# A change to a kernel

A Trainium2 kernel in Tile for eight cores. Each change is traced through the code before it is run; then its result is given, and at the end why.

## The inputs

From the reference program:

~~~python
kernel_name = 'mk_seq_preln_d2_jaxref_r8_9f8cfd'
~~~

The reference program's inputs, by name, type and shape, before any split over the cores:

~~~text
L0_attn_x: bfloat16 [4, 512, 256]
L0_attn_q_kernel: bfloat16 [16, 256, 128]
L0_attn_kv_kernel: bfloat16 [2, 8, 256, 128]
L0_attn_out_kernel: bfloat16 [16, 128, 256]
L0_attn_q_norm_scale: bfloat16 [128]
L0_attn_k_norm_scale: bfloat16 [128]
L0_ffn_gate_w: bfloat16 [16, 256]
L0_ffn_w1: bfloat16 [16, 352, 256]
L0_ffn_w2: bfloat16 [16, 256, 176]
L0_ffn_shared_w1: bfloat16 [704, 256]
L0_ffn_shared_w2: bfloat16 [256, 352]
L1_attn_Wq: bfloat16 [256, 256]
L1_attn_Wk: bfloat16 [256, 256]
L1_attn_Wv: bfloat16 [256, 256]
L1_attn_Wo: bfloat16 [256, 256]
L1_attn_bo: bfloat16 [256]
L1_ffn_w1: bfloat16 [1024, 256]
L1_ffn_b1: bfloat16 [1024]
L1_ffn_w2: bfloat16 [256, 1024]
L1_ffn_b2: bfloat16 [256]
~~~

## The kernel

This version passes the check below. Lines that stand in the diff are not repeated here, as marked.

~~~python
import math
import ml_dtypes
import numpy as np
from concourse import bass, mybir
from concourse.libnrt import get_dma_mask_from_physical, logical_to_physical_core_id
BF, F16, F32, I32 = mybir.dt.bfloat16, mybir.dt.float16, mybir.dt.float32, mybir.dt.int32
ACT = mybir.ActivationFunctionType
ALU = mybir.AluOpType
AX = mybir.AxisListType
POOL = mybir.EngineType.Pool
ALL = [list(range(8))]
CORES = ("core_a", "core_b", "hbm")
ATTN_SCALE = 0.08838834764831845
SET_EXP, SET_LN_EXP, SET_GELU = 0, 6, 10
SUM_LO, SUM_HI = 1e-30, 1e30
def input_shard_spec():
    return {
        "L0_attn_x": (("core_a", "core_b"), None, None),
        "L0_attn_q_kernel": ("hbm", None, None),
        "L0_attn_kv_kernel": (None, "hbm", None, None),
        "L0_attn_out_kernel": ("hbm", None, None),
        "L0_ffn_w1": (CORES, None, None),
        "L0_ffn_w2": (CORES, None, None),
        "L1_ffn_w1": (CORES, None),
        "L1_ffn_w2": (None, CORES),
    }
def _const_tables():
    bf = ml_dtypes.bfloat16
    ident = np.eye(128, dtype=np.float32)
    rot = np.zeros((128, 128), np.float32)
    for h in range(64):
        rot[h + 64, h] = -1.0
        rot[h, h + 64] = 1.0
# ... lines 34 to 45 stand in the diff
        f = np.arange(352)
        flat[r].reshape(-1)[:352] = 2 * r + f // 176
    sel = np.zeros((17, 25, 128), np.float32)
    for k, row in enumerate(flat.reshape(24, 128)):
        sel[row, k, np.arange(128)] = 1.0
    sel[16, 24, :] = 1.0
    return big, big16, sel.reshape(17, 25 * 128).astype(bf)
def _peer(arm, rank):
    phys = logical_to_physical_core_id(arm.logical - arm.logical % 8 + rank)
    return dict(
        pid=phys % 8,
        routing_id=arm.pa.rid,
        dma_engine_mask=get_dma_mask_from_physical(arm.pa.phys, phys),
    )
def kernel(tc, ins, outs):
    nc = tc.nc
    ins = {k: v[:] for k, v in ins.items()}
    V, S, G, P, SY = nc.vector, nc.scalar, nc.gpsimd, nc.tensor, nc.sync
    pid = nc.partition_id()
    half = pid % 2
    big_np, big16_np, sel_np = _const_tables()
    big_d = nc.inline_tensor(big_np, name="ktab")
    big16_d = nc.inline_tensor(big16_np, name="ktab16")
    sel_d = nc.inline_tensor(sel_np, name="ksel")
    import contextlib
    with contextlib.ExitStack() as st:
        cp = st.enter_context(tc.sbuf_pool(name="consts", bufs=1))
        def T(shape, dt, name):
            return cp.tile(shape, dt, name=name)
        sp = st.enter_context(tc.sbuf_pool(name="small", bufs=4))
        p0cm = tc.sbuf_pool(name="l0", bufs=1)
        l0p = p0cm.__enter__()
        def T0(shape, dt, name):
            return l0p.tile(shape, dt, name=name)
        def act_table(set_id):
            ld = mybir.InstLoadActFuncSet(name=nc.get_next_instruction_name(), act_func_set_id=set_id, ins=[], outs=[])
            return tc.keep_in_program_order(S.add_instruction(ld))
        act_table(SET_LN_EXP)
        xin = T0([128, 4, 256], BF, "xin")
        xd = ins["L0_attn_x"].rearrange("b t d -> (b t) d")
# ... lines 86 to 94 stand in the diff
        S.dma_start(out=gq[:, 1:2], in_=ins["L0_attn_k_norm_scale"].unsqueeze(1))
        kvd = ins["L0_attn_kv_kernel"]
        wk = T0([128, 4, 2, 128], BF, "wk")
        SY.dma_start(out=wk[:], in_=kvd[0].rearrange("n (p k) h -> p n k h", k=2))
        wq = T0([128, 8, 2, 128], BF, "wq")
        SY.dma_start(out=wq[:], in_=ins["L0_attn_q_kernel"].rearrange("n (p k) h -> p n k h", k=2))
        wv = T0([128, 4, 2, 128], BF, "wv")
        SY.dma_start(out=wv[:], in_=kvd[1].rearrange("n (p k) h -> p n k h", k=2))
        nat1 = T0([128, 2, 3, 256], BF, "nat1")
        for j, p0, p1, e, i0 in ((0, 0, 128, 0, 0), (1, 0, 48, 0, 128), (1, 48, 128, 1, 0), (2, 0, 96, 1, 80)):
            S.dma_start(
                out=nat1[p0:p1, :, j, :],
                in_=ins["L0_ffn_w1"][e].rearrange("(g i) h -> i g h", g=2)[i0 : i0 + p1 - p0],
            )
        sw1 = ins["L0_ffn_shared_w1"].rearrange("(g i) h -> i g h", g=2)
        SY.dma_start(out=nat1[96:128, :, 2, :], in_=sw1[bass.ds(pid * 32, 32)])
        natc = T0([128, 2, 256], BF, "natc")
        S.dma_start(out=natc[0:96], in_=sw1[256:352])
        nat2 = T0([128, 2, 384], BF, "nat2")
        for e in range(2):
            S.dma_start(
                out=nat2[:, :, e * 176 : (e + 1) * 176],
                in_=ins["L0_ffn_w2"][e].rearrange("(k p) i -> p k i", p=128),
            )
        sw2 = ins["L0_ffn_shared_w2"].rearrange("(k p) i -> p k i", p=128)
        SY.dma_start(out=nat2[:, :, 352:384], in_=sw2[:, :, bass.ds(pid * 32, 32)])
        natc2 = T0([128, 2, 96], BF, "natc2")
        S.dma_start(out=natc2[:], in_=sw2[:, :, 256:352])
        f1n = T0([128, 256], BF, "f1n")
        S.dma_start(out=f1n[:], in_=ins["L1_ffn_w1"])
        f2n = T0([128, 2, 128], BF, "f2n")
        S.dma_start(out=f2n[:], in_=ins["L1_ffn_w2"].rearrange("(k p) f -> p k f", p=128))
        gwn = T0([16, 256], BF, "gwn")
        S.dma_start(out=gwn[:], in_=ins["L0_ffn_gate_w"])
        wo = T0([128, 8, 256], BF, "wo")
# ... lines 130 to 159 stand in the diff
            G.tensor_copy(wpad[:, i, :, :, 0:16], l1w[:, i].rearrange("p k (n c) -> p k n c", c=16))
        gqf = T0([128, 2], F32, "gqf")
        V.tensor_copy(gqf[:], gq[:])
        tabs = T0([128, 2, 2, 512], F16, "tabs")
        for i in range(2):
            V.tensor_scalar(tabs[:, i, 0, :], cosT, gqf[:, i : i + 1], None, op0=ALU.mult)
            V.tensor_scalar(tabs[:, i, 1, :], sinT, gqf[:, i : i + 1], None, op0=ALU.mult)
        va = T([128, 4, 4, 129], F16, "va")
# ... lines 168 to 175 stand in the diff
        xnT = T0([128, 2, 512], F16, "xnT")
        qT = T0([128, 8, 512], F16, "qT")
        kT = T0([128, 4, 512], F16, "kT")
        rk = T0([128, 16], F32, "rk")
        PT = T0([128, 4, 4, 2, 256], BF, "PT")
        enc = T0([128, 4, 8, 128], F16, "enc")
        rca = T([128, 32], F32, "rca")
        encT = T0([128, 4, 8, 128], F16, "encT")
        part = T([128, 4, 256], F16, "part")
        prec = T([128, 2, 256], F16, "prec")
        x1 = T([128, 2, 256], F32, "x1")
        x2 = T([128, 2, 256], F32, "x2")
# ... lines 188 to 216 stand in the diff
            return nc.values_load(fl[:], min_val=0, max_val=1)
        with tc.psum_pool(name="ps0", bufs=1, reuse_waits="tile") as ps0, tc.sbuf_pool(name="w0", bufs=3, reuse_waits="tile") as wp:
# ... lines 219 to 225 stand in the diff
                    P.matmul(ps[:], lhsT=w[:, k, :], rhs=xnT[:, k, :], start=k == 0, stop=k == 1)
                qs = wp.tile([128, 512], F16, name="qs")
                S.copy(qs[:], ps[:])
                sq = wp.tile([128, 512], BF, name="sq")
                G.tensor_tensor(sq[:], qs[:], qs[:], op=ALU.mult)
                u = wp.tile([128, 512], F16, name="u")
                V.tensor_tensor(u[:], qs[:], tabs[:, gi, 0, :], op=ALU.mult)
                w_ = wp.tile([128, 512], F16, name="w_")
                V.tensor_tensor(w_[:], qs[:], tabs[:, gi, 1, :], op=ALU.mult)
                rp = pt([128, 512], F32, "rope")
# ... lines 236 to 242 stand in the diff
                for j in range(4):
# ... lines 244 to 249 stand in the diff
                    for k in range(2):
                        blocks.append(nat1[:, g, j, k::2])
            for j in range(3):
                for hh in range(2):
                    blocks.append(nat2[:, hh, 128 * j : 128 * j + 128])
# ... lines 255 to 265 stand in the diff
            for hh in range(2):
                P.transpose(tp[0:96, 4 + hh, :], natc2[:, hh, :], ident)
            for k in range(2):
                P.transpose(tp[:, 6 + k, 0:16], gwn[:, k::2], ident[0:16, 0:16])
# ... lines 270 to 275 stand in the diff
                cc.wait_inc(recv, inc, acquire=[every[:]])
            for j in range(4):
# ... lines 278 to 286 stand in the diff
                        P.matmul(o[:, h, :], lhsT=src(j, h), rhs=va[:, j, g, :], start=j == js[0], stop=j == js[-1])
# ... lines 288 to 293 stand in the diff
                    ss = pt([128, 512], F32, "ssq")
                    P.matmul(ss[:], lhsT=ones_n[:], rhs=sq[:], start=True, stop=True)
                    r = wp.tile([128, 512], F32, name="r")
                    S.activation(r[:], ss[:], ACT.Ln, bias=epst[:, 1:2])
                    S.activation(r[:], r[:], ACT.Exp, scale=-0.5)
                    V.tensor_tensor(qT[:, n, :], rp[:], r[:], op=ALU.mult)
# ... lines 300 to 312 stand in the diff
                negm = T0([128, 256], F32, "negm")
                V.tensor_scalar(negm[:], masks, 1.0, 1e30, op0=ALU.subtract, op1=ALU.mult)
                for t in range(4):
                    for g in range(4):
                        js = [j for j in (t - 1, t) if j >= 0]
                        pts = {}
                        for h in range(2):
                            sm = wp.tile([128, 2, 128], F32, name="sm")
                            for i, j in enumerate(js):
                                m0 = (t - j) * 128
                                sc = pt([128, 128], F32, "sc", 2)
                                P.matmul(sc[:], lhsT=kT[:, g, 128 * j : 128 * j + 128], rhs=qT[:, 2 * g + h, 128 * t : 128 * t + 128], start=True, stop=True)
                                ssb = wp.tile([128, 128], F32, name="ssb")
                                V.scalar_tensor_tensor(ssb[:], sc[:], rk[:, g * 4 + j : g * 4 + j + 1], masks[:, m0 : m0 + 128], op0=ALU.mult, op1=ALU.mult)
                                V.tensor_tensor(ssb[:], ssb[:], negm[:, m0 : m0 + 128], op=ALU.add)
                                st_ = pt([128, 128], F32, "proj", 2)
                                P.transpose(st_[:], ssb[:], identf[:])
                                V.tensor_copy(sm[:, i, :], st_[:])
                            n_ = len(js)
                            mx = sp.tile([128, 1], F32, name="mx")
                            V.tensor_reduce(mx[:], sm[:, 0:n_, :], axis=AX.XY, op=ALU.max, negate=True)
                            pb = wp.tile([128, 2, 128], BF, name="pb")
                            S.activation(pb[:, 0:n_, :], sm[:, 0:n_, :], ACT.Exp, bias=mx[:])
                            for i, j in enumerate(js):
                                st_ = pt([128, 128], BF, "proj", 2)
                                P.transpose(st_[:], pb[:, i, :], ident)
                                pj = wp.tile([128, 128], BF, name="pj", bufs=6)
# ... lines 340 to 354 stand in the diff
                for arm in tc.SwitchCoreId(n=128, engines=[POOL]):
                    rank = arm.logical % 8
                    to = _peer(arm, rank ^ 1)
                    cc.remote_dma(dst[:], src_of(rank), remote_sem=recv, **to)
# ... lines 359 to 379 stand in the diff
                m8 = sp.tile([128, 8], F32, name="m8")
                V.max(m8[:], lgs[:])
                nm = sp.tile([128, 1], F32, name="nm")
                V.tensor_scalar(nm[:], m8[:, 0:1], -1.0, None, op0=ALU.mult)
                ex = sp.tile([128, 16], F32, name="ex")
                S.activation(ex[:], lgs[:], ACT.Exp, bias=nm[:])
                sm = sp.tile([128, 1], F32, name="esum")
                V.tensor_reduce(sm[:], ex[:], axis=AX.X, op=ALU.add)
                V.reciprocal(sm[:], sm[:])
                V.scalar_tensor_tensor(ex[:], lgs[:], m8[:, 5:6], ex[:], op0=ALU.is_ge, op1=ALU.mult)
# ... lines 390 to 396 stand in the diff
                n = 128 if i < 24 else 96
                gu = pt([128, 2, 256], F32, "gu", 3)
                for g in range(2):
                    for k in range(2):
                        if i < 24:
                            c0 = ((j * 2 + g) * 2 + k) * 128
                            w = every[:, r, c0 : c0 + 128]
                        else:
                            w = wc[:, g, k, :]
                        P.matmul(gu[0:n, g, :], lhsT=w, rhs=xmT[:, k, :], start=k == 0, stop=k == 1)
# ... lines 407 to 413 stand in the diff
                V.tensor_tensor(ac[0:n], cb[0:n], hh[0:n], op=ALU.mult)
# ... lines 415 to 479 stand in the diff
                    for t in range(2):
                        s = pt([128, 2, 2, 256], F32, "sc", 3)
                        sf = s[:, 0].rearrange("p a b -> p (a b)")
                        P.matmul(sf, lhsT=q1T[32 * i : 32 * i + 32, hg, 128 * t : 128 * t + 128], rhs=k1T[32 * i : 32 * i + 32, hg, :], start=True, stop=True)
                        mx = sp.tile([128, 1], F32, name="mx")
                        V.tensor_reduce(mx[:], sf, axis=AX.X, op=ALU.max)
                        V.tensor_scalar(mx[:], mx[:], -0.25, None, op0=ALU.mult)
                        pb = wp.tile([128, 512], BF, name="pb1")
                        S.activation(pb[:], sf, ACT.Exp, scale=0.25, bias=mx[:])
                        tp = pt([128, 4, 128], BF, "o1")
                        for jt in range(4):
                            P.transpose(tp[:, jt, :], pb[:, 128 * jt : 128 * jt + 128], ident)
                        pj = wp.tile([128, 4, 128], BF, name="pj1")
                        V.tensor_copy(pj[:], tp[:])
                        o = pt([128, 17], F32, "o0")
                        for jt in range(4):
                            P.matmul(o[:], lhsT=pj[:, jt, :], rhs=v1a[:, jt, n, :], start=jt == 0, stop=jt == 3)
# ... lines 497 to 549 stand in the diff
                rank = arm.logical % 8
                if rank:
                    cc.remote_dma(gath[:, rank], outb[:], remote_sem=recv, **_peer(arm, 0))
                else:
                    cc.wait_entry_barrier(synchronizes=[])
                    me = logical_to_physical_core_id(arm.logical)
                    total = 0
                    for r in range(1, 8):
                        frm = logical_to_physical_core_id(arm.logical - rank + r)
# ... lines 559 to 562 stand in the diff
~~~

## The check

Each version is built for the chip and then run in the instruction-level simulator with its race detector on. The run must end, and the outputs must be finite and agree with the reference within bounds. A version can fail by a data race, a semaphore race, a deadlock, NaN or inf, wrong values, a read of memory that it has not written, or a refusal by the build. The simulator fills memory that was never written with NaN and refuses most reads of bytes that still belong to an earlier tile. Tile gives a tile its slot at its first write; tiles of one tag take their slots in the order in which the code first writes them, while other ready work may be reordered; a deadlock over slots is found when the kernel is built.

## Change 1, to the kernel above

~~~diff
--- before.py
+++ after.py
@@ -34,12 +34,13 @@
     p = np.arange(128)[:, None]
     c = np.arange(128)[None, :]
     masks = np.concatenate([(p <= c), (p > c)], axis=1).astype(np.float32)
+    negm = np.where(masks > 0, 0.0, -1e30).astype(np.float32)
     frac = np.arange(0, 128, 2, dtype=np.float32) / 128
     ts = np.float32(10000.0) ** frac
     ang = (np.arange(512, dtype=np.float32)[None, :] / ts[:, None]).astype(np.float32)
     cos = np.concatenate([np.cos(ang)] * 2, axis=0)
     sin = np.concatenate([np.sin(ang)] * 2, axis=0)
-    big = np.concatenate([ident, rot, masks], axis=1).astype(bf)
+    big = np.concatenate([ident, rot, masks, negm, negm], axis=1).astype(bf)
     big16 = np.concatenate([ident, cos, sin], axis=1).astype(np.float16)
     flat = np.full((8, 3, 128), 16, np.int64)
     for r in range(8):
@@ -86,9 +87,10 @@
         SY.dma_start(out=xin[:], in_=xd.rearrange("(t p) d -> p t d", p=128))
         big16 = T([128, 128 + 1024], F16, "big16")
         SY.dma_start(out=big16[:], in_=big16_d[:, :])
-        big = T([128, 512], BF, "big")
+        big = T([128, 1024], BF, "big")
         SY.dma_start(out=big[:], in_=big_d[:, :])
         ident, rot, masks = big[:, 0:128], big[:, 128:256], big[:, 256:512]
+        negm2 = big[:, 512:1024].rearrange("p (a b) -> p a b", a=2)
         ident16, cosT, sinT = big16[:, 0:128], big16[:, 128:640], big16[:, 640:1152]
         gq = T0([128, 2], BF, "gq")
         S.dma_start(out=gq[:, 0:1], in_=ins["L0_attn_q_norm_scale"].unsqueeze(1))
@@ -130,30 +132,29 @@
         SY.dma_start(out=wo[:], in_=ins["L0_attn_out_kernel"].rearrange("n h d -> h n d"))
         xown = T([128, 2, 256], BF, "xown")
         SY.dma_start(out=xown[:], in_=xd[bass.ds(half * 256, 256)].rearrange("(t p) d -> p t d", p=128))
-        sel = T([17, 25 * 128], BF, "sel")
-        SY.dma_start(out=sel[:], in_=sel_d[:, :])
+        sel = T([128, 25 * 128], BF, "sel")
+        V.memset(sel[:], 0.0)
+        SY.dma_start(out=sel[0:17, :], in_=sel_d[:, :])
         l1w = T([128, 4, 2, 256], BF, "l1w")
         for i, nm in enumerate(("L1_attn_Wq", "L1_attn_Wk", "L1_attn_Wv")):
             SY.dma_start(out=l1w[:, i], in_=ins[nm].rearrange("(p k) c -> p k c", k=2))
         SY.dma_start(out=l1w[:, 3], in_=ins["L1_attn_Wo"].rearrange("(k p) c -> p k c", p=128))
-        brow = T([1, 256 + 1024 + 256], BF, "brow")
-        SY.dma_start(out=brow[:, 0:256], in_=ins["L1_attn_bo"].unsqueeze(0))
-        SY.dma_start(out=brow[:, 256:1280], in_=ins["L1_ffn_b1"].unsqueeze(0))
-        SY.dma_start(out=brow[:, 1280:1536], in_=ins["L1_ffn_b2"].unsqueeze(0))
+        brow = T([128, 1024], BF, "brow")
+        V.memset(brow[:], 0.0)
+        SY.dma_start(out=brow[0:1, :], in_=ins["L1_ffn_b1"].unsqueeze(0))
+        bob2 = T([128, 2, 256], BF, "bob2")
+        SY.dma_start(out=bob2[:, 0, :], in_=ins["L1_attn_bo"].unsqueeze(0).to_broadcast([128, 256]))
+        SY.dma_start(out=bob2[:, 1, :], in_=ins["L1_ffn_b2"].unsqueeze(0).to_broadcast([128, 256]))
         ones_n = T([128, 128], BF, "ones_n")
         G.memset(ones_n[:], 1.0 / 128.0)
-        ones1 = T([1, 256], BF, "ones1")
+        ones1 = T([128, 256], BF, "ones1")
         G.memset(ones1[:], 1.0)
         onesf = T([128, 128], F32, "onesf")
         G.memset(onesf[:], 1.0)
-        mhalf = T([128, 4], F32, "mhalf")
-        G.memset(mhalf[:], -0.5)
         epst = T([128, 4], F32, "epst")
         G.memset(epst[:, 0:1], 1e-5)
         G.memset(epst[:, 1:2], 1e-6)
         G.memset(epst[:, 2:3], math.log(ATTN_SCALE))
-        gath = T([128, 8, 2, 256], BF, "gath")
-        G.memset(gath[:], 0.0)
         wpad = T([128, 2, 2, 16, 32], BF, "wpad")
         G.memset(wpad[:], 0.0)
         for i in range(2):
@@ -168,8 +169,8 @@
         G.memset(va[:, :, :, 128:129], 1.0)
         v1a = T([128, 4, 16, 17], F16, "v1a")
         G.memset(v1a[:, :, :, 16:17], 1.0)
-        every = T([128, 8, 2816], BF, "every")
-        slot = T0([128, 2816], BF, "slot")
+        every = T([128, 8, 2820], BF, "every")
+        slot = T0([128, 2820], BF, "slot")
         wc = T([128, 2, 2, 96], BF, "wc")
         w2c = T([128, 256], BF, "w2c")
         gT = T([128, 2, 16], BF, "gT")
@@ -188,29 +189,31 @@
         x3 = T([128, 2, 256], F32, "x3")
         xlT = T([128, 2, 256], F16, "xlT")
         xpT = T([128, 2, 256], F16, "xpT")
-        def layer_norm(src, ntile, dst, psum, tag, dstT):
-            mv = sp.tile([128, ntile, 2], F32, name="mv", tag=f"mv{ntile}")
-            for t in range(ntile):
-                bs = sp.tile([128, 6], F32, name="bs")
-                V.bn_stats(bs[:], src[:, t, :])
-                V.bn_aggr(mv[:, t, :], bs[:])
-            rs = sp.tile([128, ntile], F32, name="rs", tag=f"rs{ntile}")
-            G.tensor_scalar(rs[:], mv[:, :, 1], 1e-5, None, op0=ALU.add)
-            G.tensor_tensor(rs[:], rs[:], mhalf[:, 0:ntile], op=ALU.pow)
-            for t in range(ntile):
-                V.tensor_scalar(dst[:, t, :], src[:, t, :], mv[:, t, 0:1], rs[:, t : t + 1], op0=ALU.subtract, op1=ALU.mult)
-            pt = psum.tile([128, 2, ntile, 128], F16, name="lnT", tag=tag)
-            for t in range(ntile):
-                for k in range(2):
-                    P.transpose(pt[:, k, t, :], dst[:, t, k::2], ident16)
-            V.tensor_copy(dstT.rearrange("p k (t c) -> p k t c", c=128), pt[:])
-        def unsafe_flag(rcp, n, psum, tag):
+        def layer_norm(src, ntile, dst, psum, tag, dstT, step=1):
+            dT = dstT.rearrange("p k (t c) -> p k t c", c=128)
+            for t0 in range(0, ntile, step):
+                mv = sp.tile([128, step, 2], F32, name="mv", tag=f"mv{step}")
+                for t in range(step):
+                    bs = sp.tile([128, 6], F32, name="bs")
+                    V.bn_stats(bs[:], src[:, t0 + t, :])
+                    V.bn_aggr(mv[:, t, :], bs[:])
+                rs = sp.tile([128, step], F32, name="rs", tag=f"rs{step}")
+                S.activation(rs[:], mv[:, :, 1], ACT.Ln, bias=epst[:, 0:1])
+                S.activation(rs[:], rs[:], ACT.Exp, scale=-0.5)
+                for t in range(step):
+                    V.tensor_scalar(dst[:, t0 + t, :], src[:, t0 + t, :], mv[:, t, 0:1], rs[:, t : t + 1], op0=ALU.subtract, op1=ALU.mult)
+                pt = psum.tile([128, 2, step, 128], F16, name="lnT", tag=tag[(t0 // step) % len(tag)])
+                for t in range(step):
+                    for k in range(2):
+                        P.transpose(pt[:, k, t, :], dst[:, t0 + t, k::2], ident16)
+                V.tensor_copy(dT[:, :, t0 : t0 + step, :], pt[:])
+        def unsafe_flag(rcp, n, psum, tag, bufs=1):
             ok = sp.tile([128, n], F32, name="ok", tag=f"ok{n}")
             V.tensor_scalar(ok[:], rcp, SUM_HI, None, op0=ALU.is_le)
             cnt = sp.tile([128, 1], F32, name="cnt")
             V.scalar_tensor_tensor(ok[:], rcp, SUM_LO, ok[:], op0=ALU.is_ge, op1=ALU.mult)
             V.tensor_reduce(cnt[:], ok[:], axis=AX.X, op=ALU.add)
-            ps = psum.tile([1, 1], F32, name="flg", tag=tag)
+            ps = psum.tile([1, 1], F32, name="flg", tag=tag, bufs=bufs)
             P.matmul(ps[:], lhsT=cnt[:], rhs=onesf[:, 0:1], start=True, stop=True)
             fl = sp.tile([1, 1], I32, name="fl")
             V.tensor_scalar(fl[:], ps[:], 128.0 * n - 0.5, None, op0=ALU.is_lt)
@@ -219,7 +222,7 @@
             def pt(shape, dt, tag, bufs=1):
                 return ps0.tile(shape, dt, name=tag, tag=tag, bufs=bufs)
             xn = T0([128, 4, 256], F16, "xn")
-            layer_norm(xin, 4, xn, ps0, "misc", xnT[:])
+            layer_norm(xin, 4, xn, ps0, ("pv0", "pv1"), xnT[:], step=2)
             def rope_head(w, gi):
                 ps = pt([128, 512], F32, "proj", 2)
                 for k in range(2):
@@ -236,7 +239,7 @@
                 P.matmul(rp[:], lhsT=ident, rhs=u[:], start=True, stop=False)
                 P.matmul(rp[:], lhsT=rot, rhs=w_[:], start=False, stop=True)
                 return sq, rp
-            ssk = pt([128, 16], F32, "misc")
+            ssk = pt([128, 16], F32, "pv0")
             for g in range(4):
                 sq, rp = rope_head(wk[:, g], 1)
                 V.tensor_copy(kT[:, g, :], rp[:])
@@ -244,6 +247,7 @@
                     P.matmul(ssk[:, g * 4 + j : g * 4 + j + 1], lhsT=sq[:, 128 * j : 128 * j + 128], rhs=ones_n[:, 0:1], start=True, stop=True)
             S.activation(rk[:], ssk[:], ACT.Ln, bias=epst[:, 1:2])
             S.activation(rk[:], rk[:], ACT.Exp, scale=-0.5, bias=epst[:, 2:3])
+            ntp = [1]
             blocks = []
             for j in range(3):
                 for g in range(2):
@@ -255,11 +259,12 @@
             blocks += [f1n[:, 0::2], f1n[:, 1::2], f2n[:, 0, :], f2n[:, 1, :]]
             for b0 in range(0, 22, 8):
                 bl = blocks[b0 : b0 + 8]
-                tp = pt([128, 8, 128], BF, "misc")
+                tp = pt([128, 8, 128], BF, f"pv{ntp[0] % 2}")
+                ntp[0] += 1
                 for i, b in enumerate(bl):
                     P.transpose(tp[:, i, :], b, ident)
                 V.tensor_copy(slot[:, b0 * 128 : (b0 + len(bl)) * 128], tp[:, 0 : len(bl), :].rearrange("p a b -> p (a b)"))
-            tp = pt([128, 8, 128], BF, "misc")
+            tp = pt([128, 8, 128], BF, f"pv{ntp[0] % 2}")
             for g in range(2):
                 for k in range(2):
                     P.transpose(tp[:, g * 2 + k, 0:96], natc[0:96, g, k::2], ident[0:96, 0:96])
@@ -270,6 +275,9 @@
             V.tensor_copy(wc[:].rearrange("p g k c -> p (g k) c"), tp[:, 0:4, 0:96])
             V.tensor_copy(w2c[0:96, :], tp[0:96, 4:6, :].rearrange("p a b -> p (a b)"))
             V.tensor_copy(gT[:], tp[:, 6:8, 0:16])
+            fa = slot[:, 2816:2820].bitcast(F32)
+            V.tensor_reduce(fa[:, 0:1], f1n[:], axis=AX.X, op=ALU.add, apply_absolute_value=True)
+            V.tensor_reduce(fa[:, 1:2], f2n[:], axis=AX.XY, op=ALU.add, apply_absolute_value=True)
             with tc.collective(replica_groups=ALL, shared_outs=[every[:]], sems=1) as cc:
                 (recv,) = cc.sems
                 inc = cc.remote_dma_broadcast_einops(every[:], slot[:], remote_sem=recv, repeat="R p f -> S p R f")
@@ -278,9 +286,11 @@
                 ps = pt([128, 512], F32, "proj", 2)
                 for k in range(2):
                     P.matmul(ps[:], lhsT=xnT[:, k, 128 * j : 128 * j + 128], rhs=wv[:, :, k, :], start=k == 0, stop=k == 1)
-                V.tensor_copy(va[:, j, :, 0:128], ps[:].rearrange("p (g h) -> p g h", g=4))
+                S.copy(va[:, j, :, 0:128], ps[:].rearrange("p (g h) -> p g h", g=4))
+            npv = [0]
             def pv(t, g, src):
-                o = pt([128, 2, 129], F32, "pv")
+                o = pt([128, 2, 129], F32, f"pv{npv[0] % 2}")
+                npv[0] += 1
                 js = [j for j in (t - 1, t) if j >= 0]
                 for h in range(2):
                     for j in js:
@@ -288,6 +298,20 @@
                 rc = rca[:, t * 8 + 2 * g : t * 8 + 2 * g + 2]
                 V.reciprocal(rc, o[:, :, 128])
                 V.tensor_tensor(enc[:, t, 2 * g : 2 * g + 2, :], o[:, :, 0:128], rc.unsqueeze(2).to_broadcast([128, 2, 128]), op=ALU.mult)
+            partA = T0([128, 4, 256], F32, "partA")
+            def out_half(a):
+                for t in range(4):
+                    et = pt([128, 4, 128], F16, "proj", 2)
+                    for n in range(4):
+                        P.transpose(et[:, n, :], enc[:, t, 4 * a + n, :], ident16)
+                    V.tensor_copy(encT[:, t, 4 * a : 4 * a + 4], et[:])
+                    ops = pt([128, 256], F32, ("rope", "ssq")[t % 2])
+                    for n in range(4 * a, 4 * a + 4):
+                        P.matmul(ops[:], lhsT=encT[:, t, n, :], rhs=wo[:, n, :], start=n == 4 * a, stop=n == 4 * a + 3)
+                    if a == 0:
+                        S.copy(partA[:, t, :], ops[:])
+                    else:
+                        V.tensor_tensor(part[:, t, :], partA[:, t, :], ops[:], op=ALU.add)
             for g in range(4):
                 for n in (2 * g, 2 * g + 1):
                     sq, rp = rope_head(wq[:, n], 0)
@@ -300,13 +324,16 @@
                 for j in range(4):
                     nq = 256 if j < 3 else 128
                     sc = pt([128, 2, 256], F32, "sc", 2)
+                    P.matmul(sc[:, :, 0:nq], lhsT=ident, rhs=negm2[:, :, 0:nq], start=True, stop=False)
                     for h in range(2):
-                        P.matmul(sc[:, h, 0:nq], lhsT=kT[:, g, 128 * j : 128 * j + 128], rhs=qT[:, 2 * g + h, 128 * j : 128 * j + nq], start=True, stop=True)
+                        P.matmul(sc[:, h, 0:nq], lhsT=kT[:, g, 128 * j : 128 * j + 128], rhs=qT[:, 2 * g + h, 128 * j : 128 * j + nq], start=False, stop=h == 1)
                     S.activation(PT[:, g, j, :, 0:nq], sc[:, :, 0:nq], ACT.Exp, scale=rk[:, g * 4 + j : g * 4 + j + 1])
-                    G.tensor_tensor(PT[:, g, j, :, 0:nq], PT[:, g, j, :, 0:nq], masks[:, 0:nq].unsqueeze(1).to_broadcast([128, 2, nq]), op=ALU.mult)
                 for t in range(4):
                     pv(t, g, lambda j, h: PT[:, g, j, h, (t - j) * 128 : (t - j) * 128 + 128])
-            flag = unsafe_flag(rca[:], 32, ps0, "misc")
+                if g == 1:
+                    out_half(0)
+            flag = unsafe_flag(rca[:], 32, ps0, "pv0")
+            out_half(1)
             with tc.If(flag != 0):
                 identf = T0([128, 128], F32, "identf")
                 V.tensor_copy(identf[:], ident)
@@ -340,15 +367,8 @@
                                 V.tensor_copy(pj[:], st_[:])
                                 pts[(j, h)] = pj
                         pv(t, g, lambda j, h: pts[(j, h)][:])
-            for t in range(4):
-                et = pt([128, 8, 128], F16, "proj", 2)
-                for n in range(8):
-                    P.transpose(et[:, n, :], enc[:, t, n, :], ident16)
-                V.tensor_copy(encT[:, t], et[:])
-                ops = pt([128, 256], F32, "rope")
-                for n in range(8):
-                    P.matmul(ops[:], lhsT=encT[:, t, n, :], rhs=wo[:, n, :], start=n == 0, stop=n == 7)
-                S.copy(part[:, t, :], ops[:])
+                out_half(0)
+                out_half(1)
         def pair_exchange(dst, src_of, stream):
             with tc.collective(replica_groups=ALL, shared_outs=[dst[:]], sems=1, stream=stream) as cc:
                 (recv,) = cc.sems
@@ -359,21 +379,23 @@
                     cc.wait_inc(recv, bin(to["dma_engine_mask"]).count("1"), acquire=[dst[:]])
         pair_exchange(prec, lambda rank: part[:, 2 * (1 - rank % 2) : 2 * (1 - rank % 2) + 2, :], "x0")
         V.tensor_tensor(x1[:], part[:, bass.ds(half * 2, 2), :], xown[:], op=ALU.add)
-        V.tensor_tensor(x1[:], x1[:], prec[:], op=ALU.add)
+        for t in range(2):
+            V.tensor_tensor(x1[:, t, :], x1[:, t, :], prec[:, t, :], op=ALU.add)
         p0cm.__exit__(None, None, None)
         with tc.psum_pool(name="ps1", bufs=1, reuse_waits="tile") as ps1, tc.sbuf_pool(name="w1", bufs=3, reuse_waits="tile") as wp:
             def pt(shape, dt, tag, bufs=1):
                 return ps1.tile(shape, dt, name=tag, tag=tag, bufs=bufs)
             xm = T([128, 2, 256], F16, "xm")
             xmT = T([128, 2, 256], F16, "xmT")
-            layer_norm(x1, 2, xm, ps1, "misc", xmT[:])
+            layer_norm(x1, 2, xm, ps1, ("misc",), xmT[:])
             lg = pt([128, 2, 16], F32, "misc")
             for t in range(2):
                 for k in range(2):
                     P.matmul(lg[:, t, :], lhsT=xmT[:, k, 128 * t : 128 * t + 128], rhs=gT[:, k, :], start=k == 0, stop=k == 1)
             comb = T([128, 2, 17], BF, "comb")
             G.memset(comb[:, :, 16:17], 1.0)
-            combT = T([17, 256], BF, "combT")
+            combT = T([128, 256], BF, "combT")
+            G.memset(combT[:], 0.0)
             for t in range(2):
                 lgs = sp.tile([128, 16], F32, name="lgs")
                 V.tensor_copy(lgs[:], lg[:, t, :])
@@ -390,7 +412,7 @@
                 V.tensor_scalar(comb[:, t, 0:16], ex[:], sm[:], None, op0=ALU.mult)
                 ct = pt([17, 128], BF, "misc")
                 P.transpose(ct[:], comb[:, t, :], ident)
-                V.tensor_copy(combT[:, 128 * t : 128 * t + 128], ct[:])
+                V.tensor_copy(combT[0:17, 128 * t : 128 * t + 128], ct[:])
             y = [pt([128, 256], F32, f"y{t}") for t in range(2)]
             for i in range(25):
                 r, j = divmod(i, 3)
@@ -407,7 +429,9 @@
                 cb = pt([128, 256], F32, "cb", 2)
                 P.matmul(cb[0:n], lhsT=sel[:, 128 * i : 128 * i + n], rhs=combT[:], start=True, stop=True)
                 sg = wp.tile([128, 256], BF, name="sg")
-                S.activation(sg[0:n], gu[0:n, 0, :], ACT.Silu)
+                silu = S.activation(sg[0:n], gu[0:n, 0, :], ACT.Silu)
+                if i == 0:
+                    tc.keep_in_program_order(silu)
                 hh = wp.tile([128, 256], BF, name="hh")
                 V.tensor_tensor(hh[0:n], gu[0:n, 1, :], sg[0:n], op=ALU.mult)
                 ac = wp.tile([128, 256], BF, name="ac")
@@ -415,65 +439,131 @@
                 w2 = every[:, r, 1536 + 256 * j : 1792 + 256 * j] if i < 24 else w2c[0:96, :]
                 for t in range(2):
                     P.matmul(y[t][:], lhsT=ac[0:n, 128 * t : 128 * t + 128], rhs=w2, start=i == 0, stop=i == 24)
+            act_table(SET_LN_EXP)
             for t in range(2):
                 V.tensor_tensor(x2[:, t, :], x1[:, t, :], y[t][:], op=ALU.add)
         p2 = st.enter_context(tc.sbuf_pool(name="l1", bufs=1, reuse_waits="tile"))
         def T2(shape, dt, name):
             return p2.tile(shape, dt, name=name)
         fq = T2([128, 2, 8, 256], BF, "fq")
-        fabs = T([128, 2], F32, "fabs")
-        for i in range(2):
-            V.tensor_reduce(fabs[:, i : i + 1], every[:, :, 2304 + 256 * i : 2560 + 256 * i], axis=AX.XY, op=ALU.add, apply_absolute_value=True)
+        gath = T2([128, 8, 2, 256], BF, "gath")
+        G.memset(gath[:], 0.0)
+        fneg = T2([128, 2, 8, 256], BF, "fneg")
+        thr = T([128, 2, 2], F32, "thr")
+        x2b = T([128, 2, 256], F32, "x2b")
+        x3b = T([128, 2, 256], F32, "x3b")
         with tc.psum_pool(name="ps2", bufs=1, reuse_waits="tile") as ps2, tc.sbuf_pool(name="w2", bufs=3, reuse_waits="tile") as wp:
             def pt(shape, dt, tag, bufs=1):
                 return ps2.tile(shape, dt, name=tag, tag=tag, bufs=bufs)
             xl = T([128, 2, 256], F16, "xl")
-            layer_norm(x2, 2, xl, ps2, "o0", xlT[:])
+            layer_norm(x2, 2, xl, ps2, ("o0", "o1"), xlT[:])
             pair_exchange(xpT, lambda rank: xlT[:], "x1")
             q1T = T2([128, 4, 256], F16, "q1T")
             k1T = T2([128, 4, 512], F16, "k1T")
-            for hg in range(0, 4, 2):
-                ps = pt([128, 2, 2, 256], F32, "sc", 3)
-                for a in range(2):
-                    for k in range(2):
-                        P.matmul(ps[:, 0, a, :], lhsT=wpad[:, 0, k, 4 * (hg + a) : 4 * (hg + a) + 4, :], rhs=xlT[:, k, :], start=k == 0, stop=k == 1)
-                V.tensor_copy(q1T[:, hg : hg + 2, :], ps[:, 0])
-            for s, src in ((0, xlT), (1, xpT)):
-                ps = pt([128, 2, 2, 256], F32, "sc", 3)
+            def project(i, src, dst):
+                ps = pt([128, 4, 256], F32, "sc", 3)
                 for hg in range(4):
                     for k in range(2):
-                        P.matmul(ps[:, hg // 2, hg % 2, :], lhsT=wpad[:, 1, k, 4 * hg : 4 * hg + 4, :], rhs=src[:, k, :], start=k == 0, stop=k == 1)
-                V.tensor_copy(k1T[:, :, 256 * s : 256 * s + 256], ps[:].rearrange("p a b c -> p (a b) c"))
-                ps = pt([128, 2, 2, 256], F32, "sc", 3)
+                        P.matmul(ps[:, hg, :], lhsT=wpad[:, i, k, 4 * hg : 4 * hg + 4, :], rhs=src[:, k, :], start=k == 0, stop=k == 1)
+                    if hg == 1:
+                        V.tensor_copy(dst[:, 0:2, :], ps[:, 0:2])
+                S.copy(dst[:, 2:4, :], ps[:, 2:4])
+            def values(s, src):
+                ps = pt([128, 4, 256], F32, "sc", 3)
                 for t in range(2):
                     for k in range(2):
-                        P.matmul(ps[:, 0, t, :], lhsT=src[:, k, 128 * t : 128 * t + 128], rhs=l1w[:, 2, k, :], start=k == 0, stop=k == 1)
-                V.tensor_copy(v1a[:, 2 * s : 2 * s + 2, :, 0:16], ps[:, 0].rearrange("p t (n c) -> p t n c", c=16))
+                        P.matmul(ps[:, t, :], lhsT=src[:, k, 128 * t : 128 * t + 128], rhs=l1w[:, 2, k, :], start=k == 0, stop=k == 1)
+                V.tensor_copy(v1a[:, 2 * s : 2 * s + 2, :, 0:16], ps[:, 0:2].rearrange("p t (n c) -> p t n c", c=16))
+            project(0, xlT, q1T)
+            project(1, xlT, k1T[:, :, 0:256])
+            values(0, xlT)
             ob = [pt([128, 16, 17], F32, f"o{t}") for t in range(2)]
             rc1 = T([128, 2, 16], F32, "rc1")
             o1 = T2([128, 2, 16, 16], F16, "o1")
-            for hp in range(8):
+            pts = {}
+            def probs(hp, c):
                 hg, i0 = divmod(2 * hp, 4)
-                pts = []
-                for c in range(2):
-                    sc = pt([128, 2, 2, 256], F32, "sc", 3)
-                    for jj in range(2):
-                        for a in range(2):
-                            b0 = 32 * (i0 + a)
-                            jt = 2 * c + jj
-                            P.matmul(sc[:, a, jj, :], lhsT=k1T[b0 : b0 + 32, hg, 128 * jt : 128 * jt + 128], rhs=q1T[b0 : b0 + 32, hg, :], start=True, stop=True)
-                    pe = wp.tile([128, 2, 2, 256], BF, name="pe", bufs=4)
-                    S.activation(pe[:], sc[:], ACT.Exp, scale=0.25)
-                    pts.append(pe)
+                sc = pt([128, 2, 2, 256], F32, "sc", 3)
+                for jj in range(2):
+                    for a in range(2):
+                        b0 = 32 * (i0 + a)
+                        jt = 2 * c + jj
+                        P.matmul(sc[:, a, jj, :], lhsT=k1T[b0 : b0 + 32, hg, 128 * jt : 128 * jt + 128], rhs=q1T[b0 : b0 + 32, hg, :], start=True, stop=True)
+                pe = wp.tile([128, 2, 2, 256], BF, name="pe", bufs=8)
+                S.activation(pe[:], sc[:], ACT.Exp, scale=0.25)
+                pts[hp, c] = pe
+            def weighted(hp):
                 for a in range(2):
                     n = 2 * hp + a
                     for t in range(2):
                         for jt in range(4):
-                            P.matmul(ob[t][:, n, :], lhsT=pts[jt // 2][:, a, jt % 2, 128 * t : 128 * t + 128], rhs=v1a[:, jt, n, :], start=jt == 0, stop=jt == 3)
-            for t in range(2):
-                V.reciprocal(rc1[:, t, :], ob[t][:, :, 16])
-                V.tensor_tensor(o1[:, t], ob[t][:, :, 0:16], rc1[:, t, :].unsqueeze(2).to_broadcast([128, 16, 16]), op=ALU.mult)
-            flag1 = unsafe_flag(rc1[:].rearrange("p t n -> p (t n)"), 32, ps2, "o0")
+                            P.matmul(ob[t][:, n, :], lhsT=pts[hp, jt // 2][:, a, jt % 2, 128 * t : 128 * t + 128], rhs=v1a[:, jt, n, :], start=jt == 0, stop=jt == 3)
+            AHEAD = 3
+            for hp in range(AHEAD):
+                probs(hp, 0)
+            project(1, xpT, k1T[:, :, 256:512])
+            values(1, xpT)
+            for hp in range(8):
+                probs(hp, 1)
+                if hp + AHEAD < 8:
+                    probs(hp + AHEAD, 0)
+                weighted(hp)
+                if hp == 0:
+                    fsum = sp.tile([128, 2], F32, name="fsum")
+                    V.tensor_reduce(fsum[:], every[:, :, 2816:2820].bitcast(F32).rearrange("p r i -> p i r"), axis=AX.X, op=ALU.add)
+                    fs = pt([128, 4, 256], F32, "sc", 3)
+                    P.matmul(fs[:, 0, 0:2], lhsT=onesf[:], rhs=fsum[:], start=True, stop=True)
+                    V.tensor_scalar(thr[:, :, 0], fs[:, 0, 0:2], 1.0 / 262144.0, 1e-8, op0=ALU.mult, op1=ALU.max)
+                    V.tensor_scalar(thr[:, :, 1], thr[:, :, 0], -0.5, None, op0=ALU.mult)
+                    V.tensor_scalar(thr[:, :, 0], thr[:, :, 0], 0.5, None, op0=ALU.mult)
+                    for i in range(2):
+                        src = every[:, :, 2304 + 256 * i : 2560 + 256 * i]
+                        V.tensor_scalar(fneg[:, i], src, thr[:, i, 1:2], None, op0=ALU.is_lt)
+                        V.tensor_scalar(fq[:, i], src, thr[:, i, 0:1], None, op0=ALU.is_gt)
+                        V.tensor_tensor(fq[:, i], fq[:, i], fneg[:, i], op=ALU.subtract)
+                    for t in range(2):
+                        V.tensor_tensor(x2b[:, t, :], x2[:, t, :], bob2[:, 0, :], op=ALU.add)
+            o1T = T2([128, 2, 2, 128], F16, "o1T")
+            xf = T2([128, 2, 256], F16, "xf")
+            xfT = T2([128, 2, 256], F16, "xfT")
+            hT = T2([128, 8, 256], BF, "hT")
+            outb = T2([128, 2, 256], BF, "outb")
+            def normalise():
+                for t in range(2):
+                    V.reciprocal(rc1[:, t, :], ob[t][:, :, 16])
+                    V.tensor_tensor(o1[:, t], ob[t][:, :, 0:16], rc1[:, t, :].unsqueeze(2).to_broadcast([128, 16, 16]), op=ALU.mult)
+            def finish(t):
+                tp = pt([128, 2, 128], F16, f"o{t}")
+                for k in range(2):
+                    P.transpose(tp[:, k, :], o1[:, t].rearrange("p n c -> p (n c)")[:, 128 * k : 128 * k + 128], ident16)
+                V.tensor_copy(o1T[:, :, t, :], tp[:])
+                ps = pt([128, 256], F32, f"o{t}")
+                for k in range(2):
+                    P.matmul(ps[:], lhsT=o1T[:, k, t, :], rhs=l1w[:, 3, k, :], start=k == 0, stop=k == 1)
+                V.tensor_tensor(x3[:, t, :], x2b[:, t, :], ps[:], op=ALU.add)
+                layer_norm(x3[:, t : t + 1, :], 1, xf[:, t : t + 1, :], ps2, (f"o{t}",), xfT[:, :, 128 * t : 128 * t + 128])
+                G.tensor_tensor(x3b[:, t, :], x3[:, t, :], bob2[:, 1, :], op=ALU.add)
+            def ffn(t):
+                tt = slice(128 * t, 128 * t + 128)
+                hp = pt([128, 8, 128], F32, "sc", 3)
+                for q in range(2):
+                    for r in range(4 * q, 4 * q + 4):
+                        P.matmul(hp[:, r, :], lhsT=brow[:, 128 * r : 128 * r + 128], rhs=ones1[:, 0:128], start=True, stop=False)
+                        for k in range(2):
+                            P.matmul(hp[:, r, :], lhsT=fq[:, 0, r, 128 * k : 128 * k + 128], rhs=xfT[:, k, tt], start=False, stop=k == 1)
+                    S.activation(hT[:, 4 * q : 4 * q + 4, tt], hp[:, 4 * q : 4 * q + 4], ACT.Gelu)
+                yp = pt([128, 256], F32, f"o{t}")
+                for r in range(8):
+                    P.matmul(yp[:], lhsT=hT[:, r, tt], rhs=fq[:, 1, r, :], start=r == 0, stop=r == 7)
+                V.tensor_tensor(outb[:, t, :], x3b[:, t, :], yp[:], op=ALU.add)
+            def tail():
+                for t in range(2):
+                    finish(t)
+                for t in range(2):
+                    ffn(t)
+            normalise()
+            tail()
+            flag1 = unsafe_flag(rc1[:].rearrange("p t n -> p (t n)"), 32, ps2, "sc", 3)
             with tc.If(flag1 != 0):
                 for n in range(16):
                     hg, i = divmod(n, 4)
@@ -497,53 +587,7 @@
                         rr = sp.tile([128, 1], F32, name="rr")
                         V.reciprocal(rr[:], o[:, 16:17])
                         V.tensor_scalar(o1[:, t, n, :], o[:, 0:16], rr[:], None, op0=ALU.mult)
-            o1T = T2([128, 2, 2, 128], F16, "o1T")
-            tp = pt([128, 2, 2, 128], F16, "o0")
-            for t in range(2):
-                for k in range(2):
-                    P.transpose(tp[:, k, t, :], o1[:, t].rearrange("p n c -> p (n c)")[:, 128 * k : 128 * k + 128], ident16)
-            V.tensor_copy(o1T[:], tp[:])
-            for t in range(2):
-                ps = pt([128, 256], F32, "o1")
-                for k in range(2):
-                    P.matmul(ps[:], lhsT=o1T[:, k, t, :], rhs=l1w[:, 3, k, :], start=k == 0, stop=False)
-                P.matmul(ps[:], lhsT=ones1[:, 0:128], rhs=brow[:, 0:256], start=False, stop=True)
-                V.tensor_tensor(x3[:, t, :], x2[:, t, :], ps[:], op=ALU.add)
-        with tc.psum_pool(name="ps3", bufs=1, reuse_waits="tile") as ps3:
-            def pt(shape, dt, tag, bufs=1):
-                return ps3.tile(shape, dt, name=tag, tag=tag, bufs=bufs)
-            fs = pt([128, 2], F32, "misc")
-            P.matmul(fs[:], lhsT=onesf[:], rhs=fabs[:], start=True, stop=True)
-            thr = T([128, 2, 2], F32, "thr")
-            V.tensor_scalar(thr[:, :, 0], fs[:], 1.0 / 262144.0, 1e-8, op0=ALU.mult, op1=ALU.max)
-            V.tensor_scalar(thr[:, :, 1], thr[:, :, 0], -0.5, None, op0=ALU.mult)
-            V.tensor_scalar(thr[:, :, 0], thr[:, :, 0], 0.5, None, op0=ALU.mult)
-            fneg = T2([128, 8, 256], BF, "fneg")
-            for i in range(2):
-                src = every[:, :, 2304 + 256 * i : 2560 + 256 * i]
-                V.tensor_scalar(fneg[:], src, thr[:, i, 1:2], None, op0=ALU.is_lt)
-                V.scalar_tensor_tensor(fq[:, i], src, thr[:, i, 0:1], fneg[:], op0=ALU.is_gt, op1=ALU.subtract)
-            xf = T2([128, 2, 256], F16, "xf")
-            xfT = T2([128, 2, 256], F16, "xfT")
-            ln_in = x3
-            layer_norm(ln_in, 2, xf, ps3, "misc", xfT[:])
-            hT = T2([128, 8, 256], BF, "hT")
-            for q in range(2):
-                hp = pt([128, 4, 256], F32, "h", 2)
-                for a in range(4):
-                    r = 4 * q + a
-                    for k in range(2):
-                        P.matmul(hp[:, a, :], lhsT=fq[:, 0, r, 128 * k : 128 * k + 128], rhs=xfT[:, k, :], start=k == 0, stop=False)
-                    P.matmul(hp[:, a, :], lhsT=brow[:, 256 + 128 * r : 384 + 128 * r], rhs=ones1[:], start=False, stop=True)
-                S.activation(hT[:, 4 * q : 4 * q + 4, :], hp[:], ACT.Gelu)
-            outb = T2([128, 2, 256], BF, "outb")
-            for t in range(2):
-                yp = pt([128, 256], F32, "yp", 2)
-                for r in range(8):
-                    P.matmul(yp[:], lhsT=hT[:, r, 128 * t : 128 * t + 128], rhs=fq[:, 1, r, :], start=r == 0, stop=False)
-                P.matmul(yp[:], lhsT=ones1[:, 0:128], rhs=brow[:, 1280:1536], start=False, stop=True)
-                V.tensor_tensor(outb[:, t, :], x3[:, t, :], yp[:], op=ALU.add)
-        V.tensor_copy(gath[:, 0], outb[:])
+                tail()
         with tc.collective(replica_groups=ALL, shared_outs=[gath[:]], sems=1, stream="out") as cc:
             (recv,) = cc.sems
             for arm in tc.SwitchCoreId(n=128, engines=[POOL]):
@@ -559,4 +603,5 @@
                         total += bin(get_dma_mask_from_physical(frm, me)).count("1")
                     cc.wait_inc(recv, total, acquire=[gath[:]])
         od = outs[0].rearrange("b t d -> (b t) d").rearrange("(r t p) d -> p r t d", p=128, t=2)
-        SY.dma_start(out=od, in_=gath[:])
+        S.dma_start(out=od[:, 0], in_=outb[:])
+        SY.dma_start(out=od[:, 1:8], in_=gath[:, 1:8])
~~~

### Trace

1. The diff, in order.
- Tables: `big` grows to 1024 columns (ident 128, rot 128, masks 256, negm 256 twice). `negm2` views columns 512:1024.
- `sel`, `brow`, `ones1` and `combT` go to 128 partitions with zero fill. `bob2` is new, `mhalf` goes, and `gath` moves to pool `l1`.
- `every` and `slot` grow to 2820 columns; `fa` holds two fp32 sums in the last four.
- `layer_norm` gets `step`, a tag tuple, and Ln/Exp in place of pow. `unsafe_flag` gets `bufs`.
- ps0: tags `misc` and `pv` become `pv0` and `pv1`. The mask becomes a matmul. `out_half` and `partA` are new.
- ps1: the first Silu is kept in order, and a table load follows the loop.
- ps2: projections are split, `probs` runs ahead, the thresholds move in, and `tail()` runs before the flag and again inside the If. ps3 goes.
- Output: row block 0 comes from `outb`, the rest from `gath[:, 1:8]`.

2. Mask matmul. `P.matmul(sc[:, :, 0:nq], lhsT=ident, rhs=negm2[:, :, 0:nq], start=True, stop=False)` covers 2×256 fp32 = 2048 B, one bank, N=512. For j=3, nq=128, so the output is 2×128 columns. Do both heads then accumulate? The first matmul sets the written bits of exactly the columns that h=0 and h=1 write later without start, so both add. The Trainium skill's PSUM page says `last_mm` has no effect on hardware, so h=0 lacking a stop loses nothing; h=1 ends the group before the read. Values: ident.T @ negm is 0 or about -1e30, finite in bf16. Adding a score and scaling by a positive `rk` gives Exp near 0 where masked. Columns 0:128 carry p<=c and 128:256 carry p>c, the same masks as before. Closed.

3. ps0 banks: proj 2, rope 1, ssq 1, sc 2, pv0 1, pv1 1 = 8. Sizes: `tp` 8×128×2 = 2048 B; `o` 2×129×4 = 1032 B; `et` 1024 B. Tag order: layer_norm takes pv0, pv1; `ssk` takes pv0; `tp` takes pv1, pv0, pv1; the last `tp` (ntp=4) takes pv0; then pv alternates. The second `tp` needs `ssk` released, and its last reader, the Ln into `rk`, stands earlier. No cycle.

4. `out_half(0)` after g==1: does it read unwritten `enc`? It reads heads 0..3, and `enc[:, t, 2 * g : 2 * g + 2, :]` has filled 0:2 and 2:4 by then. `out_half(1)` reads 4..7 after g=3. `partA` is written for every t in half 0 and read in half 1. The add has one PSUM input, which is legal for VectorE. The If reruns both halves after repairing `enc`. Closed.

5. SBUF in the first phase is tight, so it is summed in bytes, padded to 32.
- consts: big16 2304, big 2048, xown 1024, sel 6400, l1w 4096, brow 2048, bob2 1024, ones 256+512+512, epst 32, wpad 4096, va 4128, v1a 2176, every 45120, wc 768, w2c 512, gT 64, rca 128, part 2048, prec 1024, x1/x2/x3 6144, xlT/xpT 2048, xm/xmT 2048, comb 96, combT 512, thr 32, x2b/x3b 4096, xl 1024, rc1 128 = 96448.
- small: about 672×4 = 2688.
- l0, with PT 16384, qT, enc and encT 8192 each, slot 5664, partA 4096 and the rest: 86560.
- w0: 8192×3 + 256×6 = 26112.

The total is 211808 against about 208 KiB, with every consts tile counted at once. It fits by about 1,200 B. Moving `gath` (8192) out pays for `partA` and `x2b`/`x3b`. The SBUF page gives 208 KiB as approximate, so some risk stays.

6. fp32 sums in a bf16 row. `slot[:, 2816:2820].bitcast(F32)` starts at byte 5632, and a row of `every` is 5640 B; both divide by 4. The 22 blocks fill 0:2816 and the two reduces fill the last 4, so the broadcast reads only written bytes. The low halves may look like bf16 NaN, but only DMA moves them as bf16; the compute reader uses `bitcast(F32)`. The weight reads stop at 2816. The mean factor 1/262144 = 1/(256·1024) matches the summed count. Closed, with slight doubt over a NaN check on DMA data.

7. Widened operands: `V.memset(sel[:], 0.0)` precedes the DMA to rows 0:17, and `combT` is zeroed before its copies, so rows 17:128 contribute 0. `brow` row 0 against `ones1` gives b1 and the other rows add 0. `bob2` repeats only a DMA source, which the DMA page allows.

8. layer_norm: rs = exp(-0.5 ln(var+1e-5)); `epst[:, 0:1]` is memset before it. Other slices: `xfT[:, :, 128 * t : 128 * t + 128]` splits into t=1, c=128. The old pow users are all replaced.

9. Table load after the Silu loop: could a late Silu run under the wrong set? The ScalarE page says the back end normally puts a load before any activation that needs one; the same covers Exp inside the second If after Gelu. No value fault is shown.

10. ps2 banks: sc 3×4096 B = 6 banks, o0 and o1 2, total 8. In `project`, VectorE reads bank 0 (hg 0,1) while PE writes bank 1 (hg 2,3). In `probs`, row tiles a=0 and a=1 write different banks of `sc`. In `ffn`, each r group ends before the next start clears the bank's bits, and Gelu reads one bank per q.

11. `pe`, bufs=8, could that deadlock? Write order: (0,0),(1,0),(2,0),(0,1),(3,0),w0,(1,1),(4,0),w1,(2,1),(5,0),w2,(3,1),(6,0),w3. The ninth, (5,0), needs the slot of (0,0), freed by w0. The eleventh, (6,0), needs the slot of (1,0), freed by w1. (7,0) needs the slot of (2,0), freed by w2. All are earlier. Early `probs(hp, 0)` reads jt 0,1, that is k1T columns 0:256, written from `xlT`. `weighted` reads all v1a after `values(1, xpT)`.

12. o0/o1: `normalise()` reads both `ob` before `finish` reuses the tags. The order per t is tp, ps, lnT, yp, each read before the next. `fs` and `flg` use "sc" with 3, matching the others. The If rewrites `o1` and calls `tail()`; `x2b` is untouched by it, so the second pass is right.

13. Biases: x2b = x2+bo, x3 = x2b+ps, x3b = x3+b2, outb = x3b+yp, equal to the removed bias matmuls. LN reads `x3` without b2, as before. GpSimd's add touches SBUF only.

14. `gath` in `l1` now overlays old l0 bytes. Could a peer write before core 0 has zeroed it? It is a `shared_outs` tile, memset before the collective in code order, and rank 0 has `cc.wait_entry_barrier`. How the senders are held is builder behaviour not printed; the declared tile carries the dependency. `gath[:, 0]` is no longer needed because `od[:, 0]` comes from `outb`, of the same [p, t, d] shape. Slots 1:8 are zeroed or received.

15. No certain fault was found. Remaining risks are the SBUF margin (step 5) and the moved `gath` (step 14). The riskiest new access is the remote write into `gath` over recycled bytes, closed by `G.memset(gath[:], 0.0)` with `shared_outs=[gath[:]]`. The forecast is a pass.

Verdict before the run: it passes the check (chance of passing: 75 in 100).

### Result

The version produced NaN or inf.

~~~text
concourse.bass_interp.WorkerFailure: Worker process crashed during simulation: 4 (exit code 1)
Worker 4 raised bass_rust.NonfiniteError: slot_190 has 1 nan elements, 0.0002770390070921986%
~~~

## Trying a fix

The message reports one NaN element in `slot`. The tile has 128 × 2820 = 360960 elements, and one of them is 0.000277 percent, the figure printed. Change 1 set this off with `fa = slot[:, 2816:2820].bitcast(F32)`: the two `V.tensor_reduce` calls store fp32 sums there, and `cc.remote_dma_broadcast_einops(every[:], slot[:], ...)` then reads the whole tile as BF. The low half of an fp32 sum is arbitrary mantissa bits; where its bits 7 to 14 are all ones and the rest of the fraction is not zero, it is a bf16 NaN. Step 6 saw this pattern but closed it. A repair can send only finite bf16 numbers without losing the threshold's precision. Splitting each sum into a bf16 value and a bf16 remainder does this in the same four columns.

~~~diff
--- before.py
+++ after.py
@@ -276,7 +276,9 @@
             V.tensor_copy(w2c[0:96, :], tp[0:96, 4:6, :].rearrange("p a b -> p (a b)"))
             V.tensor_copy(gT[:], tp[:, 6:8, 0:16])
-            fa = slot[:, 2816:2820].bitcast(F32)
+            fa = T0([128, 2], F32, "fa")
             V.tensor_reduce(fa[:, 0:1], f1n[:], axis=AX.X, op=ALU.add, apply_absolute_value=True)
             V.tensor_reduce(fa[:, 1:2], f2n[:], axis=AX.XY, op=ALU.add, apply_absolute_value=True)
+            V.tensor_copy(slot[:, 2816:2818], fa[:])
+            V.tensor_tensor(slot[:, 2818:2820], fa[:], slot[:, 2816:2818], op=ALU.subtract)
             with tc.collective(replica_groups=ALL, shared_outs=[every[:]], sems=1) as cc:
                 (recv,) = cc.sems
@@ -511,5 +513,6 @@
                 if hp == 0:
                     fsum = sp.tile([128, 2], F32, name="fsum")
-                    V.tensor_reduce(fsum[:], every[:, :, 2816:2820].bitcast(F32).rearrange("p r i -> p i r"), axis=AX.X, op=ALU.add)
+                    for i in range(2):
+                        V.tensor_reduce(fsum[:, i : i + 1], every[:, :, 2816 + i :: 2], axis=AX.XY, op=ALU.add)
                     fs = pt([128, 4, 256], F32, "sc", 3)
                     P.matmul(fs[:, 0, 0:2], lhsT=onesf[:], rhs=fsum[:], start=True, stop=True)
~~~

All 2820 columns of `slot` now hold finite bf16 numbers. Columns 2816 and 2818 rebuild the first sum, 2817 and 2819 the second, each to about 2^-17 relative before 1024 rows average out, far finer than a bf16 weight step. The new `fa` takes 32 B of the about 1,200 B that step 5 left. The run stopped at the first broadcast, so a fault in the second layer or in the output exchange could still be hidden. Chance of passing: 77 in 100.

The patched version passed the check.

The run confirms that finite numbers in all 2820 columns remove the NaN, and that neither the rest of the kernel nor the extra tile fails the check; the patched version was not run on a chip. The patch satisfies the check rather than mending a wrong result: the thresholds came from sound sums before it, and the kernel still computes the same thresholds up to rounding. It gives up the full fp32 sums for two bf16 terms each. "The run stopped at the first broadcast" is likely only: the message names a tile, not an access. With the patch, the printed code has no bitcast left.

## Why change 1 failed

The deciding point is that `slot` was checked for finiteness as bf16, the dtype of the view through which it was read, whatever dtype the eventual reader uses. The percentage in the message, one element in 360960, shows it; the access that met the check is not named, and the broadcast of `slot[:]` is the likely one.

Before the change `slot` had 2816 columns, all filled with bf16 weights by `V.tensor_copy`, so no element held half of another number.

The sums themselves were sound: `slot` and `every` share one dtype, the broadcast pushes bytes, and the only printed compute reader bitcasts back to F32. Nothing printed shows harm to the values; only the checker is seen to object.

The trace in hindsight. Step 6 reached the fault and let it go. It wrote that "The low halves may look like bf16 NaN, but only DMA moves them as bf16", and closed "with slight doubt over a NaN check on DMA data". It assumed without checking that a move is not inspected in the dtype of the view it reads, here bf16. Step 15 then dropped the doubt from its list of risks.

The printed code gave the odds. The two sums over 128 partitions make 256 low halves per core, 2048 over eight cores. If those bits were near uniform, about one in 256 would have an all-ones exponent, roughly eight in all. Sums of 256 bf16 magnitudes can fill low bits, so a NaN pattern was probable rather than remote.

The margin in step 5 and the `gath` order in step 14 were ranked above this; the patched version leaves `gath` unchanged, adds a small tile and still passes. Step 1 has one slip that the diff shows: `ones1` is filled with 1.0, not zero. Nothing turns on it, since step 7 relies on the zero rows of `brow`.

To carry over. When a change bitcasts fp32 data into a bf16 tile that is then sent whole as bf16, check the low halves for NaN patterns under the simulator's finiteness check, even if every arithmetic reader bitcasts back.
